# A change to a kernel

A Trainium2 kernel in raw Bass. Each change is traced through the code before it is run; then its result is given, and at the end why.

## The inputs

The reference program's inputs, by name, type and shape:

~~~text
x: float32 [32, 32, 128]
cond_64: float32 [32, 64]
L0_cond_wt: float32 [8, 128]
L0_cond_wg: float32 [8, 64]
L0_cond_w_gate: float32 [8, 128, 64]
L0_cond_w_up: float32 [8, 128, 64]
L0_cond_w_down: float32 [8, 64, 128]
L0_cond_sw_gate: float32 [128, 128]
L0_cond_sw_up: float32 [128, 128]
L0_cond_sw_down: float32 [128, 128]
L0_ffn_ln1_w: float32 [128]
L0_ffn_ln1_b: float32 [128]
L0_ffn_in_proj_w: float32 [384, 128]
L0_ffn_in_proj_b: float32 [384]
L0_ffn_out_proj_w: float32 [128, 128]
L0_ffn_out_proj_b: float32 [128]
L0_ffn_ln2_w: float32 [128]
L0_ffn_ln2_b: float32 [128]
L0_ffn_router_w: float32 [8, 128]
L0_ffn_w1: float32 [8, 128, 256]
L0_ffn_w2: float32 [8, 256, 128]
~~~

## The kernel

This version passes the check below. Parts that the changes do not touch are left out, as marked.

~~~python
from contextlib import ExitStack
import concourse.bass as bass
from concourse import mybir
F32 = mybir.dt.float32
F32R = mybir.dt.float32r
I32 = mybir.dt.int32
U32 = mybir.dt.uint32
ALU = mybir.AluOpType
ACT = mybir.ActivationFunctionType
AX_X = mybir.AxisListType.X
P = 128
HALVES = 2
BATCH = 32
SEQ = 32
D = 128
GROUPS = 4
GB = 4
N = GROUPS * P
NB = GROUPS * GB
E = 8
M = 64
CB = E * M // P + 1
ROUTED = CB - 1
SHARED = CB - 1
F = 256
FB = E * F // P
LAG = 3
HEADS = 16
HD = D // HEADS
HG = 4
RT = HEADS // HG
EPS = 1e-5
LEAK = 0.01
MASKED = -1e30
RSQRT_SEED = 0x5F3759DF
ROW_BQ, ROW_BK, ROW_BV, ROW_LN1W, ROW_LN1B, ROW_LN2W, ROW_LN2B = range(7)
ROW_WT, ROW_ROUTER, ROWS = 7, 15, 23
GROW_WG, GROWS = 32, 40
def build(nc, x, cond, wt, wg, w_gate, w_up, w_down, sw_gate, sw_up, sw_down, ln1_w, ln1_b, in_w, in_b,
          out_w, out_b, ln2_w, ln2_b, router_w, w1, w2, out):
    with ExitStack() as ctx:
        def sb(name, shape, dt=F32):
            return ctx.enter_context(nc.sbuf_tensor(name, shape, dt))
        def bank(name):
            return ctx.enter_context(nc.psum_tensor(name, [P, N], F32))
        def sem(name):
            return ctx.enter_context(nc.semaphore(name))
        b_h0 = bank("b_h0")
        b_h1 = bank("b_h1")
        b_w = bank("b_w")
        b_y = bank("b_y")
        b_s0 = bank("b_s0")
# ... lines 53 to 62 stand in the diff
        cols = sb("cols", [P, ROWS])
        gcols = sb("gcols", [P, GROWS])
        cond4 = sb("cond4", [P, GB, SEQ])
        bias_k = sb("bias_k", [P, HG])
        wgate = sb("wgate", [P, CB, P])
        wup = sb("wup", [P, CB, P])
        wdown = sb("wdown", [P, CB, D])
        wgate_h, wgate_l = sb("wgate_h", [P, CB, P], F32R), sb("wgate_l", [P, CB, P], F32R)
        wup_h, wup_l = sb("wup_h", [P, CB, P], F32R), sb("wup_l", [P, CB, P], F32R)
        proj = sb("proj", [P, 4, D])
        projT = sb("projT", [P, 4, D])
        qkT_h, qkT_l = sb("qkT_h", [P, 2, D], F32R), sb("qkT_l", [P, 2, D], F32R)
# ... lines 75 to 78 left out
        w2_h, w2_l = sb("w2_h", [P, FB, D], F32R), sb("w2_l", [P, FB, D], F32R)
        ident = sb("ident", [P, P])
# ... lines 81 to 84 left out
        headmask = sb("headmask", [P, HG])
        vmask = sb("vmask", [P, HG, HD])
        sel_r = sb("sel_r", [2 * E, E, P], F32R)
        selp_r = sb("selp_r", [2 * E, ROUTED, P], F32R)
        expert = sb("expert", [P, E])
        xT = sb("xT", [P, HALVES, N])
        xT_h, xT_l = sb("xT_h", [P, HALVES, N], F32R), sb("xT_l", [P, HALVES, N], F32R)
        gate_s = sb("gate_s", [P, 2, N])
        leaky = sb("leaky", [P, 2, N])
        gu = sb("gu", [P, 2, N])
        wb_s = sb("wb_s", [P, 2, N])
        mid = sb("mid", [P, 2, N])
        y_tok = sb("y_tok", [P, HALVES, GROUPS, D])
        hn = sb("hn", [P, 2, GROUPS, D])
        hT = sb("hT", [P, 2, N])
        hT_h, hT_l = sb("hT_h", [P, N], F32R), sb("hT_l", [P, N], F32R)
        h2_h, h2_l = sb("h2_h", [P, HALVES, N], F32R), sb("h2_l", [P, HALVES, N], F32R)
        qT = sb("qT", [P, N])
        kx = sb("kx", [P, HG, N])
        vc = sb("vc", [P, NB, RT, HD])
        vx = sb("vx", [P, NB, RT, HG, HD])
        mx = sb("mx", [P, RT, GROUPS * HG])
        prob = sb("prob", [P, RT, N])
        sel = prob[0:2 * E, 0:2].rearrange("k r (e p) -> k (r e) p", p=P)
        probT = sb("probT", [P, RT, N])
        psum = sb("psum", [P, GROUPS, RT, HG])
        rsum = sb("rsum", [P, GROUPS * HEADS])
        att = wup[:, 0:GROUPS]
        attT = wgate[:, 0:GROUPS].rearrange("p g q -> p (g q)")
        x1_tok = sb("x1_tok", [P, HALVES, GROUPS, D])
        p_h, p_l = sb("p_h", [P, LAG, N], F32R), sb("p_l", [P, LAG, N], F32R)
        gel = w1_s[:, 0:FB // 2].rearrange("p (s b) q -> p s (b q)", s=2)
        pm = w1_s[:, FB // 2:FB].rearrange("p (s b) q -> p s (b q)", s=2)
        yT = w2_s[:, 0:GROUPS].rearrange("p b q -> p (b q)")
# ... lines 119 to 125 stand in the diff
        rs = sb("rs", [P, 4, GROUPS])
        expo = sb("expo", [P, GROUPS, E])
# ... lines 128 to 135 left out
        pool_const, pool_chain, pool_mid, pool_yb, pool_vx, pool_xo, pool_lo, pool_w1, pool_w2 = (
            sem(s) for s in ("pool_const", "pool_chain", "pool_mid", "pool_yb", "pool_vx", "pool_xo",
                             "pool_lo", "pool_w1", "pool_w2"))
        act_cols, act_x, act_proj, act_g, act_wb, act_gT, act_y, act_hT, act_qk, act_exp, act_pT = (
            sem(s) for s in ("act_cols", "act_x", "act_proj", "act_g", "act_wb", "act_gT", "act_y", "act_hT",
# ... lines 141 to 149 stand in the diff
        pe_x, pe_cols, pe_proj, pe_g, pe_u, pe_wb, pe_down, pe_log, pe_gT, pe_hT = (
            sem(s) for s in ("pe_x", "pe_cols", "pe_proj", "pe_g", "pe_u", "pe_wb", "pe_down", "pe_log",
                             "pe_gT", "pe_hT"))
# ... lines 153 to 159 stand in the diff
        block = ctx.enter_context(nc.Block())
        def tile_rows(ap, c, b):
# ... lines 162 to 193 left out
        def _(pool):
            chain = [0]
            def link(ins):
                chain[0] += 1
                ins.then_inc(pool_chain, 1)
                pool.wait_ge(pool_chain, chain[0])
# ... lines 200 to 215 left out
            link(pool.memset(vmask[:], 1.0))
            link(pool.affine_select(out=vmask[:], in_=vmask[:], compare_op=ALU.is_ge, fill=0.0, base=0,
# ... lines 218 to 244 stand in the diff
                pool.tensor_tensor(x_tok[:, c], x_tok[:, c], x1_tok[:, c], ALU.add).then_inc(pool_xo, 1)
            def ffn_low(c, i):
                k = FB * c + i
                pool.wait_ge(dve_ph, k + 1)
                if k >= LAG:
                    pool.wait_ge(pe_y, k - LAG + 1)
                pool.tensor_tensor(p_l[:, k % LAG], pm[:, k % 2], p_h[:, k % LAG].bitcast(F32),
                                   ALU.subtract).then_inc(pool_lo, 1)
            def weight_low(which, i):
                full, high, low, src, dst = ((w1_s, w1_h, w1_l, act_w1, pool_w1), (w2_s, w2_h, w2_l, act_w2, pool_w2))[which]
# ... lines 255 to 279 stand in the diff
                ffn_low(1, i)
        @block.scalar
        def _(act):
            act.dma_start(wgate[:, SHARED, :], sw_gate).then_inc(ld_shared, 16)
# ... lines 284 to 302 stand in the diff
            def route_T(j):
                act.wait_ge(pe_gT, j + 1)
                nc.scalar.copy(gT[:, GT_SLOT[j]], b_rt[j][0:2 * E, :]).then_inc(act_gT, 1)
# ... lines 306 to 308 left out
            def norm_T(j):
                slot = j // HALVES
                w, b = ((ROW_LN1W, ROW_LN1B), (ROW_LN2W, ROW_LN2B))[slot]
                act.wait_ge(pe_hT, j + 1)
# ... lines 313 to 349 stand in the diff
                act.wait_ge(pe_h, k + 1)
                if k == 0:
                    act.wait_ge(pool_w1, FB // 4)
                if k >= 2:
                    act.wait_ge(dve_pm, k - 1)
                nc.scalar.activation(gel[:, k % 2], b_h[c][i % len(b_h[c])][:], ACT.Gelu).then_inc(act_gel, 1)
            def y_out(c):
# ... lines 357 to 363 stand in the diff
            x_in(0)
            for high, full, ld in ((wgate_h, wgate, ld_gate), (wup_h, wup, ld_up)):
# ... lines 366 to 372 left out
            def w_high(which, i):
                high, full, ld, done = ((w1_h, w1_s, ld_w1, act_w1), (w2_h, w2_s, ld_w2, act_w2))[which]
                if i == 0:
                    act.wait_ge(ld, 16)
                nc.scalar.copy(high[:, 4 * i:4 * i + 4], full[:, 4 * i:4 * i + 4]).then_inc(done, 1)
# ... lines 378 to 382 left out
            x_in(1)
            act.wait_ge(pe_proj, 1)
# ... lines 385 to 432 stand in the diff
            route_T(3)
            y_out(0)
# ... lines 435 to 438 left out
        def _(dve):
            chain = [0]
            def link(ins):
                chain[0] += 1
                ins.then_inc(dve_chain, 1)
                dve.wait_ge(dve_chain, chain[0])
# ... lines 445 to 454 left out
            def route(j):
# ... lines 456 to 474 left out
                for t in range(2):
                    ins = dve.tensor_tensor(rt[:, 1 + t], ex, wide(topi[:, :, t]), ALU.is_equal)
# ... lines 477 to 493 left out
            def gate_up(c, n):
                k = CB * c + n
                dve.wait_ge(act_g, k + 1)
# ... lines 497 to 510 stand in the diff
                    dve.wait_ge(act_y, c + 1)
# ... lines 512 to 535 stand in the diff
                dve.wait_ge(act_hT, j + 1)
                if j == 1:
                    dve.wait_ge(pe_k, 1)
                dve.tensor_copy(high, hT[:, j // HALVES]).then_inc(dve_hh, 1)
                dve.wait_ge(dve_hh, j + 1)
# ... lines 541 to 547 stand in the diff
                dve.tensor_tensor(prob[:, r].rearrange("p (q t) -> p q t", t=SEQ), s,
                                  mx[:, r].unsqueeze(2).broadcast_to([P, GROUPS * HG, SEQ]),
                                  ALU.subtract).then_inc(dve_dif, 1)
            def soft_sum(c, r):
                dve.wait_ge(act_exp, RT * c + r + 1)
                dve.tensor_reduce(psum[:, :, r], prob[:, r].rearrange("p (g h t) -> p g h t", g=GROUPS, h=HG),
                                  AX_X, ALU.add).then_inc(dve_sum, 1)
            def attend(c):
                dve.wait_ge(dve_sum, RT * (c + 1))
                link(dve.reciprocal(rsum[:], psum[:].rearrange("p g r h -> p (g r h)")))
                dve.wait_ge(pe_pv, RT * (c + 1))
# ... lines 559 to 571 stand in the diff
                k = FB * c + i
                dve.wait_ge(act_gel, k + 1)
# ... lines 574 to 580 left out
                if k >= LAG:
                    dve.wait_ge(pe_y, k - LAG + 1)
                dve.tensor_copy(p_h[:, k % LAG], pm[:, k % 2]).then_inc(dve_ph, 1)
# ... lines 584 to 590 stand in the diff
            w_low(0)
            w_low(1)
# ... lines 593 to 602 left out
            dve.wait_ge(dve_const, E + 5)
            gate_up(0, 0)
            route(0)
# ... lines 606 to 652 stand in the diff
                ffn(1, i)
                if i == 1:
# ... lines 655 to 657 left out
        def _(pe):
            def three(dst, wh, wl, xh, xl, first, last, before_low=None):
                pe.matmul(dst, wh, xh, start=first, stop=False)
                pe.matmul(dst, wl, xh, start=False, stop=False)
                if before_low:
                    pe.wait_ge(*before_low)
                return pe.matmul(dst, wh, xl, start=False, stop=last)
# ... lines 665 to 671 stand in the diff
                if k < 2:
                    pe.wait_ge(dve_w, 2 * k + 2)
                if n == 0:
                    pe.wait_ge(dve_xh, c + 1)
                if k >= 1:
                    pe.wait_ge(act_g, k)
                three(b_h0[:], wgate_h[:, j], wgate_l[:, j], xT_h[:, c], xT_l[:, c], True, True,
                      (dve_x, c + 1) if n == 0 else None).then_inc(pe_g, 1)
                if k >= 1:
# ... lines 681 to 691 stand in the diff
                if n == 0:
                    pe.wait_ge(dve_gu, CB * c + 1)
                    if c == 0:
                        pe.wait_ge(ld_down, 32)
# ... lines 696 to 703 stand in the diff
                ins.then_inc(pe_down, 1)
            def cond_logits(c):
# ... lines 706 to 715 stand in the diff
                pe.wait_ge(act_cols, 3)
                pe.matmul(b_t[:, 0:E], cond4[:].rearrange("k b s -> k (b s)"), gcols[:, GROW_WG:GROWS],
                          start=True, stop=True).then_inc(pe_lg, 1)
            def route_T(j):
                pe.wait_ge(dve_split, j + 1)
                for g in range(GROUPS):
# ... lines 722 to 755 stand in the diff
                ch = slice(r * HG * HD, (r + 1) * HG * HD)
# ... lines 757 to 763 left out
            def prob_T(c, r):
                pe.wait_ge(act_exp, RT * c + r + 1)
                if r == 0:
                    pe.wait_ge(act_v, c + 1)
# ... lines 768 to 801 stand in the diff
                ins.then_inc(pe_log, 1)
            def ffn_up(c, i):
                k = FB * c + i
                banks = b_h[c]
                if c == 0:
                    if i % 4 == 0:
# ... lines 808 to 819 stand in the diff
            def ffn_weights(c, e):
# ... lines 821 to 828 stand in the diff
                          stop=True).then_inc(pe_wb, 1)
            def ffn_down(c, i):
                k = FB * c + i
                pe.wait_ge(dve_ph, k + 1)
# ... lines 833 to 848 stand in the diff
            block_up(0, 0)
# ... lines 850 to 860 left out
            for k in range(4):
                ins = pe.transpose(b_o[:, k * P:(k + 1) * P], proj[:, k], ident[:])
            ins.then_inc(pe_proj, 1)
# ... lines 864 to 935 stand in the diff
                if i == FB + 1:
# ... lines 937 to 969 left out
~~~

## The check

Each version is built for the chip and then run in the instruction-level simulator with its race detector on. The run must end, and the outputs must be finite and agree with the reference within bounds. A version can fail by a data race, a semaphore race, a deadlock, NaN or inf, wrong values, a read of memory that it has not written, or a refusal by the build. The simulator fills memory that was never written with NaN and refuses most reads of bytes that still belong to an earlier tile.

## Change 1, to the kernel above

~~~diff
--- before.py
+++ after.py
@@ -53,10 +53,12 @@
         b_s1 = bank("b_s1")
         b_t = bank("b_t")
         b_o = bank("b_o")
-        b_s = [b_s0, b_s1]
-        b_h = [[b_h0, b_h1], [b_h0, b_h1, b_s0, b_s1]]
-        b_we = [[b_w], [b_w, b_t]]
-        b_rt = [b_w, b_w, b_w, b_s0]
+        b_s = [[b_s0, b_s1], [b_h0, b_h1]]
+        b_tr = [b_t, b_w]
+        b_ov = [b_o, b_y]
+        b_h = [[b_s0, b_s1], [b_h1, b_s0, b_s1, b_h0]]
+        b_we = [[b_t, b_h0], [b_w, b_t]]
+        b_rt = [b_w, b_o, b_t, b_w]
         x_tok = sb("x_tok", [P, HALVES, GROUPS, D])
         rows = sb("rows", [ROWS, D])
         grows = sb("grows", [GROWS, D])
@@ -119,7 +121,7 @@
         o_tok = w2_s[:, GROUPS:3 * GROUPS].rearrange("p (c g) h -> p c g h", c=HALVES)
         stat6 = sb("stat6", [P, GROUPS, 6])
         stat2 = sb("stat2", [P, GROUPS, 2])
-        lnw = sb("lnw", [P, 3, GROUPS])
+        lnw = sb("lnw", [P, 4, GROUPS])
         top = sb("top", [P, GROUPS, E])
         topi = sb("topi", [P, GROUPS, E], U32)
         rt = sb("rt", [P, 5, GROUPS, E])
@@ -141,9 +143,9 @@
                              "act_qk", "act_exp", "act_pT"))
         act_aT, act_re, act_gel, act_yT, act_w1, act_w2, act_wh = (
             sem(s) for s in ("act_aT", "act_re", "act_gel", "act_yT", "act_w1", "act_w2", "act_wh"))
-        dve_chain, dve_const, dve_xh, dve_x, dve_w, dve_gu, dve_split, dve_ld, dve_hn = (
+        dve_chain, dve_const, dve_xh, dve_x, dve_w, dve_gu, dve_split, dve_ld = (
             sem(s) for s in ("dve_chain", "dve_const", "dve_xh", "dve_x", "dve_w", "dve_gu", "dve_split",
-                             "dve_ld", "dve_hn"))
+                             "dve_ld"))
         dve_hh, dve_hl, dve_kx, dve_dif, dve_att, dve_x1, dve_pm, dve_ph, dve_out, dve_qk = (
             sem(s) for s in ("dve_hh", "dve_hl", "dve_kx", "dve_dif", "dve_att", "dve_x1", "dve_pm", "dve_ph",
                              "dve_out", "dve_qk"))
@@ -153,7 +155,8 @@
         pe_q, pe_k, pe_v, pe_s, pe_pT, pe_pv, pe_sum, pe_aT, pe_o, pe_h, pe_y, pe_yT = (
             sem(s) for s in ("pe_q", "pe_k", "pe_v", "pe_s", "pe_pT", "pe_pv", "pe_sum", "pe_aT", "pe_o",
                              "pe_h", "pe_y", "pe_yT"))
-        act_v, dve_sum, act_lg, pe_lg = sem("act_v"), sem("dve_sum"), sem("act_lg"), sem("pe_lg")
+        act_v, act_lg, act_hn, dve_sum, dve_mid, dve_st, pe_lg, pool_rs = (
+            sem(s) for s in ("act_v", "act_lg", "act_hn", "dve_sum", "dve_mid", "dve_st", "pe_lg", "pool_rs"))
         st_out = sem("st_out")
         GT_SLOT = [0, 0, 1, 0]
         ORDER = [SHARED, 0, 1, 2, 3]
@@ -218,27 +221,40 @@
                                     pattern=[[-SEQ, HG], [0, HD]], channel_multiplier=1))
             pool.affine_select(out=vmask[:], in_=vmask[:], compare_op=ALU.is_ge, fill=0.0, base=SEQ - 1,
                                pattern=[[SEQ, HG], [0, HD]], channel_multiplier=-1).then_inc(pool_const, 1)
-            def mids(c, n):
-                k, s = ROUTED * c + n, n % 2
-                pool.wait_ge(dve_gu, CB * c + n + 2)
-                pool.wait_ge(act_wb, k + 1)
-                if k >= 2:
-                    pool.wait_ge(pe_down, CB * (c if n >= 2 else c - 1) + (n if n >= 2 else n + 4))
-                pool.tensor_tensor(mid[:, s], gu[:, (n + 1) % 2], wb_s[:, s], ALU.mult).then_inc(pool_mid, 1)
+            def mids(n):
+                k, s = CB + n + 1, n % 2
+                pool.wait_ge(dve_gu, k + 1)
+                pool.wait_ge(act_wb, n + 1)
+                if n == 0:
+                    pool.wait_ge(dve_mid, ROUTED)
+                pool.wait_ge(pe_down, CB + n if n >= 2 else n + 4)
+                pool.tensor_tensor(mid[:, s], gu[:, k % 2], wb_s[:, s], ALU.mult).then_inc(pool_mid, 1)
+            def norm_scale(j):
+                pool.wait_ge(dve_st, j + 1)
+                v, y, t, nb = (lnw[:, i] for i in range(4))
+                link(pool.tensor_scalar(v, stat2[:, :, 1], EPS, None, ALU.add))
+                link(pool.tensor_scalar(y.bitcast(I32), v.bitcast(I32), -0.5, float(RSQRT_SEED), ALU.mult, ALU.add))
+                for _step in range(3):
+                    link(pool.tensor_tensor(t, y, y, ALU.mult))
+                    link(pool.tensor_tensor(t, t, v, ALU.mult))
+                    link(pool.tensor_scalar(t, t, -0.5, 1.5, ALU.mult, ALU.add))
+                    link(pool.tensor_tensor(y, t, y, ALU.mult))
+                link(pool.tensor_tensor(nb, stat2[:, :, 0], y, ALU.mult))
+                pool.tensor_scalar(nb, nb, -1.0, None, ALU.mult).then_inc(pool_rs, 1)
             def residual_bias(c):
                 pool.wait_ge(act_y, c + 1)
                 if c == 0:
                     pool.wait_ge(ld_proj, 48)
-                pool.wait_ge(dve_hn, c + 1)
+                pool.wait_ge(act_hn, c + 1)
                 pool.tensor_tensor(y_tok[:, c], y_tok[:, c], bo[:].unsqueeze(1).broadcast_to([P, GROUPS, D]),
                                    ALU.add).then_inc(pool_yb, 1)
-            def spread_values(c):
-                pool.wait_ge(act_v, c + 1)
+            def spread_values(c, r):
+                if r == 0:
+                    pool.wait_ge(act_v, c + 1)
                 if c:
-                    pool.wait_ge(pe_pv, RT * c)
-                v = vc[:].rearrange("p b r d -> p (b r) d").unsqueeze(2).broadcast_to([P, NB * RT, HG, HD])
-                pool.tensor_tensor(vx[:].rearrange("p b r h d -> p (b r) h d"), v,
-                                   vmask[:].unsqueeze(1).broadcast_to([P, NB * RT, HG, HD]),
+                    pool.wait_ge(pe_pv, r + 1)
+                pool.tensor_tensor(vx[:, :, r], vc[:, :, r].unsqueeze(2).broadcast_to([P, NB, HG, HD]),
+                                   vmask[:].unsqueeze(1).broadcast_to([P, NB, HG, HD]),
                                    ALU.mult).then_inc(pool_vx, 1)
             def residual_in(c):
                 pool.wait_ge(dve_x1, c + 1)
@@ -255,25 +271,30 @@
                 pool.wait_ge(src, i + 1)
                 b = slice(4 * i, 4 * i + 4)
                 pool.tensor_tensor(low[:, b], full[:, b], high[:, b].bitcast(F32), ALU.subtract).then_inc(dst, 1)
+            for which in range(2):
+                for n in range(FB // 4):
+                    if (which, n) == (1, 2):
+                        norm_scale(0)
+                    weight_low(which, n)
             for n in range(ROUTED):
-                mids(0, n)
-            weight_low(0, 0)
-            residual_bias(0)
-            weight_low(0, 1)
-            for n in range(ROUTED):
-                mids(1, n)
-                if n == 0:
-                    spread_values(0)
-                if n == 1:
-                    weight_low(0, 2)
+                mids(n)
+                if n < 2:
+                    spread_values(0, 2 * n)
+                    spread_values(0, 2 * n + 1)
                 if n == 2:
-                    weight_low(0, 3)
-            for n in range(FB // 4):
-                weight_low(1, n)
+                    residual_bias(0)
+            norm_scale(1)
+            spread_values(1, 0)
+            spread_values(1, 1)
+            norm_scale(2)
+            spread_values(1, 2)
+            spread_values(1, 3)
             residual_bias(1)
             residual_in(0)
-            spread_values(1)
-            for i in range(FB):
+            ffn_low(0, 0)
+            ffn_low(0, 1)
+            norm_scale(3)
+            for i in range(2, FB):
                 ffn_low(0, i)
             residual_in(1)
             for i in range(FB):
@@ -284,19 +305,27 @@
             act.dma_start(wup[:, SHARED, :], sw_up).then_inc(ld_shared, 16)
             def x_in(c):
                 act.wait_ge(pe_x, c + 1)
-                nc.scalar.copy(xT[:, c], b_s[c][:]).then_inc(act_x, 1)
+                nc.scalar.copy(xT[:, c], b_s[0][c][:]).then_inc(act_x, 1)
             def gate_copy(c, n):
                 k = CB * c + n
                 act.wait_ge(pe_g, k + 1)
                 if k >= 2:
                     act.wait_ge(dve_gu, k - 1)
                 nc.scalar.copy(gate_s[:, k % 2], b_h0[:]).then_inc(act_g, 1)
-            def weights_copy(c, n):
-                k = ROUTED * c + n
-                act.wait_ge(pe_wb, k + 1)
-                if k >= 2:
-                    act.wait_ge(pool_mid, k - 1)
+            def weights_copy(n):
+                act.wait_ge(pe_wb, ROUTED + n + 1)
+                if n >= 2:
+                    act.wait_ge(pool_mid, n - 1)
                 nc.scalar.copy(wb_s[:, n % 2], b_w[:]).then_inc(act_wb, 1)
+            def norm_apply(j):
+                slot, c = j // HALVES, j % HALVES
+                act.wait_ge(pool_rs, j + 1)
+                if c:
+                    act.wait_ge(pe_hT, j)
+                for g in range(GROUPS):
+                    ins = nc.scalar.activation(hn[:, slot, g], (y_tok, x1_tok)[slot][:, c, g], ACT.Identity,
+                                               scale=lnw[:, 1, g:g + 1], bias=lnw[:, 3, g:g + 1])
+                ins.then_inc(act_hn, 1)
             def route_exp(j, scale):
                 act.wait_ge(dve_ld, j + 1)
                 nc.scalar.activation(expo[:], rt[:, 0], ACT.Exp, scale=scale).then_inc(act_re, 1)
@@ -313,37 +342,37 @@
                 if j % HALVES:
                     act.wait_ge(dve_hl, j)
                     act.wait_ge(*((pe_v, 1) if slot == 0 else (pe_log, 3)))
-                nc.scalar.activation(hT[:, slot], b_t[:], ACT.Identity, scale=cols[:, w:w + 1],
+                nc.scalar.activation(hT[:, slot], b_tr[j % HALVES][:], ACT.Identity, scale=cols[:, w:w + 1],
                                      bias=cols[:, b:b + 1]).then_inc(act_hT, 1)
             def qk_copy(c):
                 act.wait_ge(pe_q, c + 1)
                 if c:
                     act.wait_ge(pe_s, RT * c)
-                nc.scalar.activation(qT[:], b_s0[:], ACT.Identity, scale=1.0,
+                nc.scalar.activation(qT[:], b_s[c][0][:], ACT.Identity, scale=1.0,
                                      bias=cols[:, ROW_BQ:ROW_BQ + 1])
                 act.wait_ge(pe_k, c + 1)
-                for h in range(HG):
-                    ins = nc.scalar.activation(kx[:, h], b_s1[:], ACT.Identity, scale=headmask[:, h:h + 1],
+                for h in range(HG // 2):
+                    ins = nc.scalar.activation(kx[:, h], b_s[c][1][:], ACT.Identity, scale=headmask[:, h:h + 1],
                                                bias=bias_k[:, h:h + 1])
                 ins.then_inc(act_qk, 1)
             def v_copy(c):
                 act.wait_ge(pe_v, c + 1)
                 if c:
-                    act.wait_ge(pool_vx, c)
-                nc.scalar.copy(vc[:].rearrange("p b r d -> p (b r d)"), b_t[:]).then_inc(act_v, 1)
+                    act.wait_ge(pool_vx, RT * c)
+                nc.scalar.copy(vc[:].rearrange("p b r d -> p (b r d)"), b_tr[c][:]).then_inc(act_v, 1)
             def soft_exp(c, r):
                 act.wait_ge(dve_dif, RT * c + r + 1)
                 nc.scalar.activation(prob[:, r], prob[:, r], ACT.Exp, scale=HD ** -0.5).then_inc(act_exp, 1)
             def prob_T(c, r):
                 act.wait_ge(pe_pT, RT * c + r + 1)
                 if c:
-                    act.wait_ge(pe_pv, RT * c)
-                nc.scalar.copy(probT[:, r], b_t[:]).then_inc(act_pT, 1)
+                    act.wait_ge(pe_pv, r + 1)
+                nc.scalar.copy(probT[:, r], b_tr[c][:]).then_inc(act_pT, 1)
             def att_T(c):
                 act.wait_ge(pe_aT, c + 1)
                 if c:
                     act.wait_ge(pe_o, c)
-                nc.scalar.activation(attT, b_s0[:], ACT.Identity, scale=1.0,
+                nc.scalar.activation(attT, b_s[c][0][:], ACT.Identity, scale=1.0,
                                      bias=cols[:, ROW_BV:ROW_BV + 1]).then_inc(act_aT, 1)
             def gelu(c, i):
                 k = FB * c + i
@@ -357,7 +386,7 @@
                 act.wait_ge(pe_y, FB * (c + 1))
                 if c:
                     act.wait_ge(pe_yT, c)
-                nc.scalar.copy(yT[:], b_y[:]).then_inc(act_yT, 1)
+                nc.scalar.copy(yT[:], b_ov[c][:]).then_inc(act_yT, 1)
             act.wait_ge(ld_shared, 32)
             for high, full in ((wgate_h, wgate), (wup_h, wup)):
                 nc.scalar.copy(high[:, SHARED], full[:, SHARED]).then_inc(act_wh, 1)
@@ -385,48 +414,65 @@
             nc.scalar.copy(projT[:].rearrange("p k h -> p (k h)"), b_o[:]).then_inc(act_proj, 1)
             gate_copy(0, 2)
             route_T(0)
-            for n in range(ROUTED):
-                weights_copy(0, n)
-                if n + 3 < CB:
-                    gate_copy(0, n + 3)
-                w_high(0, n)
+            w_high(0, 0)
+            w_high(0, 1)
+            gate_copy(0, 3)
+            w_high(0, 2)
+            w_high(0, 3)
+            gate_copy(0, 4)
+            w_high(1, 0)
+            w_high(1, 1)
             gate_copy(1, 0)
+            w_high(1, 2)
+            w_high(1, 3)
+            gate_copy(1, 1)
             y_copy(0)
+            gate_copy(1, 2)
+            route_exp(1, 0.5)
+            norm_apply(0)
             norm_T(0)
-            route_exp(1, 0.5)
-            gate_copy(1, 1)
+            route_T(1)
             qk_copy(0)
+            weights_copy(0)
+            gate_copy(1, 3)
             v_copy(0)
-            route_T(1)
-            weights_copy(1, 0)
-            gate_copy(1, 2)
-            for i in range(FB // 4):
-                w_high(1, i)
-            for r in range(RT):
-                soft_exp(0, r)
-                if r < 3:
-                    weights_copy(1, r + 1)
-                prob_T(0, r)
-                if r < 2:
-                    gate_copy(1, r + 3)
+            weights_copy(1)
+            soft_exp(0, 0)
+            soft_exp(0, 1)
+            gate_copy(1, 4)
+            weights_copy(2)
+            prob_T(0, 0)
+            soft_exp(0, 2)
+            weights_copy(3)
+            prob_T(0, 1)
+            soft_exp(0, 3)
             y_copy(1)
+            prob_T(0, 2)
+            prob_T(0, 3)
+            norm_apply(1)
             norm_T(1)
             att_T(0)
             qk_copy(1)
+            v_copy(1)
+            norm_apply(2)
+            soft_exp(1, 0)
             norm_T(2)
-            v_copy(1)
+            soft_exp(1, 1)
+            prob_T(1, 0)
+            soft_exp(1, 2)
+            prob_T(1, 1)
             route_exp(2, 1.0)
-            for r in range(RT):
-                soft_exp(1, r)
-                if r == 1:
-                    route_T(2)
+            soft_exp(1, 3)
+            route_T(2)
+            prob_T(1, 2)
+            prob_T(1, 3)
             for i in range(FB):
                 gelu(0, i)
-                if 1 <= i < 5:
-                    prob_T(1, i - 1)
-                if i == 7:
+                if i == 0:
                     att_T(1)
-                if i == 12:
+                if i == 3:
+                    norm_apply(3)
+                if i == 4:
                     norm_T(3)
             route_exp(3, 1.0)
             gelu(1, 0)
@@ -497,14 +543,20 @@
                 g = gate_s[:, k % 2]
                 link(dve.scalar_tensor_tensor(leaky[:, k % 2], g, LEAK, g, ALU.mult, ALU.max))
                 dve.wait_ge(pe_u, k + 1)
-                if c and n < 2:
-                    dve.wait_ge(pool_mid, ROUTED * c)
-                elif n == 2:
+                if n == 2:
                     dve.wait_ge(pe_down, CB * c + 1)
-                elif n > 2:
-                    dve.wait_ge(pool_mid, ROUTED * c + n - 2)
-                dve.tensor_tensor(gu[:, n % 2], leaky[:, k % 2], b_h1[:], ALU.mult).then_inc(dve_gu, 1)
-            def norm(j):
+                elif c and n > 2:
+                    dve.wait_ge(pool_mid, n - 2)
+                elif k > 2:
+                    dve.wait_ge(dve_mid, k - 2)
+                dve.tensor_tensor(gu[:, k % 2], leaky[:, k % 2], b_h1[:], ALU.mult).then_inc(dve_gu, 1)
+            def mids(n):
+                dve.wait_ge(dve_gu, n + 2)
+                dve.wait_ge(pe_wb, n + 1)
+                if n >= 2:
+                    dve.wait_ge(pe_down, n)
+                dve.tensor_tensor(mid[:, n % 2], gu[:, (n + 1) % 2], b_w[:], ALU.mult).then_inc(dve_mid, 1)
+            def norm_stats(j):
                 slot, c = j // HALVES, j % HALVES
                 src = (y_tok, x1_tok)[slot][:, c]
                 if slot == 0:
@@ -512,24 +564,20 @@
                 for g in range(GROUPS):
                     ins = dve.bn_stats(stat6[:, g], src[:, g])
                 link(ins)
+                if j:
+                    dve.wait_ge(pool_rs, j)
+                    dve.wait_ge(act_hn, j)
                 for g in range(GROUPS):
                     ins = dve.bn_aggr(stat2[:, g], stat6[:, g])
-                link(ins)
-                v, y, t = (lnw[:, i] for i in range(3))
-                link(dve.tensor_scalar(v, stat2[:, :, 1], EPS, None, ALU.add))
-                link(dve.tensor_scalar(t.bitcast(I32), v.bitcast(I32), 1, None, ALU.arith_shift_right))
-                link(dve.tensor_scalar(y.bitcast(I32), t.bitcast(I32), -1.0, float(RSQRT_SEED), ALU.mult, ALU.add))
-                for _step in range(3):
-                    link(dve.tensor_tensor(t, y, y, ALU.mult))
-                    link(dve.scalar_tensor_tensor(t, t, -0.5, v, ALU.mult, ALU.mult))
-                    link(dve.scalar_tensor_tensor(y, t, 1.5, y, ALU.add, ALU.mult))
+                ins.then_inc(dve_st, 1)
+            def k_copy(c):
+                dve.wait_ge(pe_k, c + 1)
                 if c:
-                    dve.wait_ge(pe_hT, j)
-                for g in range(GROUPS):
-                    ins = dve.tensor_scalar(hn[:, slot, g], src[:, g], stat2[:, g, 0:1], y[:, g:g + 1],
-                                            ALU.subtract, ALU.mult)
-                ins.then_inc(dve_hn, 1)
-                dve.wait_ge(dve_hn, j + 1)
+                    dve.wait_ge(pe_s, RT * c)
+                for h in range(HG // 2, HG):
+                    ins = dve.tensor_scalar(kx[:, h], b_s[c][1][:], headmask[:, h:h + 1], bias_k[:, h:h + 1],
+                                            ALU.mult, ALU.add)
+                ins.then_inc(dve_kx, 1)
             def norm_split(j):
                 high, low = ((hT_h[:], hT_l[:]), (hT_h[:], hT_l[:]),
                              (h2_h[:, 0], h2_l[:, 0]), (h2_h[:, 1], h2_l[:, 1]))[j]
@@ -541,7 +589,7 @@
                 dve.tensor_tensor(low, hT[:, j // HALVES], high.bitcast(F32), ALU.subtract).then_inc(dve_hl, 1)
             def soft_max(c, r):
                 dve.wait_ge(pe_s, RT * c + r + 1)
-                s = b_s[r % 2][:].rearrange("p (q t) -> p q t", t=SEQ)
+                s = b_s[c][r % 2][:].rearrange("p (q t) -> p q t", t=SEQ)
                 link(dve.tensor_reduce(mx[:, r], s, AX_X, ALU.max))
                 if c:
                     dve.wait_ge(pe_pT, RT * (c - 1) + r + 1)
@@ -559,13 +607,13 @@
                 if c:
                     dve.wait_ge(pe_aT, c)
                 dve.tensor_tensor(att.rearrange("p g (n d) -> p (g n) d", d=HD),
-                                  b_o[:].rearrange("p (q d) -> p q d", d=HD),
+                                  b_ov[c][:].rearrange("p (q d) -> p q d", d=HD),
                                   rsum[:].unsqueeze(2).broadcast_to([P, GROUPS * HEADS, HD]),
                                   ALU.mult).then_inc(dve_att, 1)
             def residual(c):
                 dve.wait_ge(pe_o, c + 1)
                 dve.wait_ge(pool_yb, c + 1)
-                dve.tensor_tensor(x1_tok[:, c], b_s1[:].rearrange("p (g h) -> p g h", h=D), y_tok[:, c],
+                dve.tensor_tensor(x1_tok[:, c], b_s[c][1][:].rearrange("p (g h) -> p g h", h=D), y_tok[:, c],
                                   ALU.add).then_inc(dve_x1, 1)
                 dve.wait_ge(dve_x1, c + 1)
             def ffn(c, i):
@@ -584,7 +632,7 @@
             def finish(c):
                 dve.wait_ge(pe_yT, c + 1)
                 dve.wait_ge(pool_xo, c + 1)
-                dve.tensor_tensor(o_tok[:, c], b_o[:].rearrange("p (g h) -> p g h", h=D), x_tok[:, c],
+                dve.tensor_tensor(o_tok[:, c], b_ov[c][:].rearrange("p (g h) -> p g h", h=D), x_tok[:, c],
                                   ALU.add).then_inc(dve_out, 1)
             for e in range(E):
                 dve.memset(expert[:, e:e + 1], float(e)).then_inc(dve_const, 1)
@@ -606,47 +654,59 @@
             gate_up(0, 1)
             x_split(1)
             gate_up(0, 2)
+            mids(0)
+            gate_up(0, 3)
+            mids(1)
+            gate_up(0, 4)
             dve.wait_ge(act_proj, 1)
             dve.tensor_copy(qkT_h[:], projT[:, 0:2]).then_inc(dve_qk, 1)
+            mids(2)
+            gate_up(1, 0)
             dve.wait_ge(dve_qk, 1)
             dve.tensor_tensor(qkT_l[:], projT[:, 0:2], qkT_h[:].bitcast(F32), ALU.subtract).then_inc(dve_qk, 1)
             dve.wait_ge(act_cols, 3)
             dve.tensor_scalar(bias_k[:], headmask[:], cols[:, ROW_BK:ROW_BK + 1], None, ALU.mult).then_inc(dve_qk, 1)
-            gate_up(0, 3)
-            gate_up(0, 4)
-            gate_up(1, 0)
-            norm(0)
+            dve.wait_ge(dve_qk, 3)
+            mids(3)
+            gate_up(1, 1)
+            norm_stats(0)
+            route(1)
             norm_split(0)
-            route(1)
-            gate_up(1, 1)
             gate_up(1, 2)
-            for r in range(RT):
-                soft_max(0, r)
-                if r < 2:
-                    gate_up(1, 3 + r)
-                if r >= 1:
-                    soft_sum(0, r - 1)
-            norm(1)
+            k_copy(0)
+            gate_up(1, 3)
+            soft_max(0, 0)
+            soft_max(0, 1)
+            gate_up(1, 4)
+            soft_sum(0, 0)
+            soft_max(0, 2)
+            soft_sum(0, 1)
+            soft_max(0, 3)
+            soft_sum(0, 2)
+            norm_stats(1)
             soft_sum(0, 3)
             attend(0)
             norm_split(1)
+            k_copy(1)
             residual(0)
-            norm(2)
+            norm_stats(2)
+            soft_max(1, 0)
+            soft_max(1, 1)
             norm_split(2)
-            soft_max(1, 0)
+            soft_sum(1, 0)
+            soft_max(1, 2)
             route(2)
-            for r in range(1, RT):
-                soft_max(1, r)
+            soft_sum(1, 1)
+            soft_max(1, 3)
+            soft_sum(1, 2)
+            soft_sum(1, 3)
+            attend(1)
             for i in range(FB):
                 ffn(0, i)
-                if 1 <= i < 5:
-                    soft_sum(1, i - 1)
+                if i == 1:
+                    residual(1)
+                    norm_stats(3)
                 if i == 5:
-                    attend(1)
-                if i == 8:
-                    residual(1)
-                    norm(3)
-                if i == 12:
                     norm_split(3)
             route(3)
             for i in range(FB):
@@ -665,7 +725,7 @@
             def x_T(c):
                 pe.wait_ge(ld_x[c], 16 * GB)
                 for g in range(GROUPS):
-                    ins = pe.transpose(b_s[c][:, g * P:(g + 1) * P], x_tok[:, c, g], ident[:])
+                    ins = pe.transpose(b_s[0][c][:, g * P:(g + 1) * P], x_tok[:, c, g], ident[:])
                 ins.then_inc(pe_x, 1)
             def block_up(c, n):
                 k, j = CB * c + n, ORDER[n]
@@ -681,11 +741,15 @@
                     pe.wait_ge(dve_gu, k)
                 three(b_h1[:], wup_h[:, j], wup_l[:, j], xT_h[:, c], xT_l[:, c], True, True).then_inc(pe_u, 1)
             def weights_up(c, n):
-                k, j = ROUTED * c + n, ORDER[n + 1]
+                j = ORDER[n + 1]
                 if n == 0:
                     pe.wait_ge(act_gT, c + 1)
+                elif c == 0:
+                    pe.wait_ge(dve_mid, n)
                 else:
-                    pe.wait_ge(act_wb, k)
+                    pe.wait_ge(act_wb, n)
+                if c and n == 0:
+                    pe.wait_ge(dve_mid, ROUTED)
                 pe.matmul(b_w[:], selp_r[:, j], gT[:, 0], start=True, stop=True).then_inc(pe_wb, 1)
             def block_down(c, n):
                 j = ORDER[n]
@@ -696,8 +760,8 @@
                     else:
                         pe.wait_ge(act_y, c)
                 else:
-                    pe.wait_ge(pool_mid, ROUTED * c + n)
-                src = gu[:, 0] if n == 0 else mid[:, (n - 1) % 2]
+                    pe.wait_ge((dve_mid, pool_mid)[c], n)
+                src = gu[:, CB * c % 2] if n == 0 else mid[:, (n - 1) % 2]
                 for g in range(GROUPS):
                     ins = pe.matmul(b_y[:, g * D:(g + 1) * D], src[:, g * P:(g + 1) * P], wdown[:, j],
                                     start=(n == 0 and g == 0), stop=(n == CB - 1), skip_group_check=True)
@@ -706,10 +770,10 @@
                 if c == 0:
                     pe.wait_ge(act_cols, 1)
                 else:
-                    pe.wait_ge(act_wb, ROUTED * c)
+                    pe.wait_ge(act_proj, 1)
                 pe.wait_ge(act_x, c + 1)
                 for g in range(GROUPS):
-                    ins = pe.matmul(b_w[:, g * E:(g + 1) * E], xT[:, c, g * P:(g + 1) * P],
+                    ins = pe.matmul(b_rt[c][:, g * E:(g + 1) * E], xT[:, c, g * P:(g + 1) * P],
                                     cols[:, ROW_WT:ROW_WT + E], start=True, stop=True)
                 ins.then_inc(pe_log, 1)
             def condition_logits():
@@ -722,34 +786,35 @@
                     ins = pe.transpose(b_rt[j][0:2 * E, g * P:(g + 1) * P], wsplit[:, g].bitcast(F32), ident[:])
                 ins.then_inc(pe_gT, 1)
             def norm_T(j):
-                pe.wait_ge(dve_hn, j + 1)
-                pe.wait_ge(*((act_lg, 1), (act_pT, RT), (act_hT, 2), (act_pT, 2 * RT))[j])
-                for g in range(GROUPS):
-                    ins = pe.transpose(b_t[:, g * P:(g + 1) * P], hn[:, j // HALVES, g], ident[:])
+                pe.wait_ge(act_hn, j + 1)
+                pe.wait_ge(*((act_lg, 1), (act_wb, ROUTED), (act_pT, RT), (act_pT, 2 * RT))[j])
+                for g in range(GROUPS):
+                    ins = pe.transpose(b_tr[j % HALVES][:, g * P:(g + 1) * P], hn[:, j // HALVES, g], ident[:])
                 ins.then_inc(pe_hT, 1)
             def qk(c):
                 pe.wait_ge(dve_qk, 2)
                 pe.wait_ge(dve_hh, c + 1)
-                pe.wait_ge(*((act_x, 2), (act_aT, 1))[c])
-                three(b_s0[:], qkT_h[:, 0], qkT_l[:, 0], hT_h[:], hT_l[:], True, True,
+                pe.wait_ge(*((act_x, 2), (act_g, 2 * CB))[c])
+                three(b_s[c][0][:], qkT_h[:, 0], qkT_l[:, 0], hT_h[:], hT_l[:], True, True,
                       (dve_hl, c + 1)).then_inc(pe_q, 1)
                 if c:
-                    pe.wait_ge(dve_x1, c)
-                three(b_s1[:], qkT_h[:, 1], qkT_l[:, 1], hT_h[:], hT_l[:], True, True).then_inc(pe_k, 1)
+                    pe.wait_ge(dve_gu, 2 * CB)
+                three(b_s[c][1][:], qkT_h[:, 1], qkT_l[:, 1], hT_h[:], hT_l[:], True, True).then_inc(pe_k, 1)
             def values_up(c):
-                pe.wait_ge(act_hT, (1, 3)[c])
+                pe.wait_ge(act_hT, c + 1)
                 wv = projT[:, 2].rearrange("p (r h d) -> p h r d", r=RT, h=HG)
                 for b in range(NB):
                     for h in range(HG):
-                        ins = pe.matmul(b_t[h * SEQ:(h + 1) * SEQ, b * RT * HD:(b + 1) * RT * HD],
+                        ins = pe.matmul(b_tr[c][h * SEQ:(h + 1) * SEQ, b * RT * HD:(b + 1) * RT * HD],
                                         hT[:, 0, b * SEQ:(b + 1) * SEQ], wv[:, h], start=True, stop=True)
                 ins.then_inc(pe_v, 1)
             def scores(c, r):
                 if r == 0:
                     pe.wait_ge(act_qk, c + 1)
+                    pe.wait_ge(dve_kx, c + 1)
                 elif r >= 2:
                     pe.wait_ge(dve_dif, RT * c + r - 1)
-                dst = b_s[r % 2]
+                dst = b_s[c][r % 2]
                 pe.matmul(dst[:], ident_r[:].rearrange("k b s -> k (b s)"),
                           causal_r[:].unsqueeze(1).broadcast_to([SEQ, GROUPS * HG, SEQ]),
                           start=True, stop=False, skip_group_check=True)
@@ -768,34 +833,35 @@
                 else:
                     pe.wait_ge(act_pT, RT * c + r)
                 for g in range(GROUPS):
-                    ins = pe.transpose(b_t[:, g * P:(g + 1) * P], prob[:, r, g * P:(g + 1) * P], ident[:])
+                    ins = pe.transpose(b_tr[c][:, g * P:(g + 1) * P], prob[:, r, g * P:(g + 1) * P], ident[:])
                 ins.then_inc(pe_pT, 1)
             def values(c, r):
                 pe.wait_ge(act_pT, RT * c + r + 1)
+                pe.wait_ge(pool_vx, RT * c + r + 1)
                 if r == 0:
-                    pe.wait_ge(pool_vx, c + 1)
-                    pe.wait_ge(*((act_proj, 1), (dve_att, 1))[c])
+                    pe.wait_ge(*((dve_split, 2), (act_y, 2))[c])
+                    if c == 0:
+                        pe.wait_ge(act_gT, 2)
                 w = HG * HD
                 for g in range(GROUPS):
                     for b in range(GB):
                         q = g * GB + b
-                        ins = pe.matmul(b_o[b * SEQ:(b + 1) * SEQ, g * D + r * w:g * D + (r + 1) * w],
+                        ins = pe.matmul(b_ov[c][b * SEQ:(b + 1) * SEQ, g * D + r * w:g * D + (r + 1) * w],
                                         probT[:, r, q * SEQ:(q + 1) * SEQ], vx[:, q, r], start=True, stop=True)
                 ins.then_inc(pe_pv, 1)
             def att_T(c):
                 pe.wait_ge(dve_att, c + 1)
                 for g in range(GROUPS):
-                    ins = pe.transpose(b_s0[:, g * P:(g + 1) * P], att[:, g], ident[:])
+                    ins = pe.transpose(b_s[c][0][:, g * P:(g + 1) * P], att[:, g], ident[:])
                 ins.then_inc(pe_aT, 1)
             def project(c):
                 pe.wait_ge(act_aT, c + 1)
                 for g in range(GROUPS):
-                    ins = pe.matmul(b_s1[:, g * D:(g + 1) * D], attT[:, g * P:(g + 1) * P], projT[:, 3],
+                    ins = pe.matmul(b_s[c][1][:, g * D:(g + 1) * D], attT[:, g * P:(g + 1) * P], projT[:, 3],
                                     start=True, stop=True)
                 ins.then_inc(pe_o, 1)
             def ffn_logits(c):
                 pe.wait_ge(act_hT, c + 3)
-                pe.wait_ge(*((act_wb, ROUTED * HALVES), (act_aT, HALVES))[c])
                 for g in range(GROUPS):
                     ins = pe.matmul(b_rt[HALVES + c][:, g * E:(g + 1) * E], hT[:, 1, g * P:(g + 1) * P],
                                     cols[:, ROW_ROUTER:ROW_ROUTER + E], start=True, stop=True)
@@ -808,12 +874,10 @@
                         pe.wait_ge(pool_w1, i // 4 + 1)
                 if i == 0:
                     pe.wait_ge(dve_hh, c + 3)
-                    if c == 0:
-                        pe.wait_ge(act_g, CB * HALVES)
-                        pe.wait_ge(dve_gu, CB * HALVES)
-                if c and i < len(banks):
-                    pe.wait_ge(*((act_gel, FB - 1), (act_gel, FB), (act_gT, 4), (dve_x1, HALVES))[i])
-                elif i >= len(banks):
+                if i < len(banks):
+                    pe.wait_ge(*((act_aT, 1), (dve_x1, 1))[i] if c == 0 else
+                               ((dve_x1, HALVES), (act_gel, FB - 1), (act_gel, FB), (dve_pm, FB))[i])
+                else:
                     pe.wait_ge(act_gel, k - len(banks) + 1)
                 three(banks[i % len(banks)][:], w1_h[:, i], w1_l[:, i], h2_h[:, c], h2_l[:, c], True, True,
                       (dve_hl, c + 3) if i == 0 else None).then_inc(pe_h, 1)
@@ -821,8 +885,10 @@
                 banks = b_we[c]
                 if e == 0:
                     pe.wait_ge(act_gT, HALVES + c + 1)
-                if c and e < len(banks):
-                    pe.wait_ge(*((dve_pm, FB), (act_hT, 4))[e])
+                if (c, e) == (0, 1):
+                    pe.wait_ge(act_aT, HALVES)
+                elif (c, e) == (1, 1):
+                    pe.wait_ge(dve_pm, FB - 2)
                 elif e >= len(banks):
                     pe.wait_ge(dve_pm, FB * c + 2 * (e - len(banks)) + 2)
                 pe.matmul(banks[e % len(banks)][:], sel_r[:, e], gT[:, GT_SLOT[HALVES + c]], start=True,
@@ -833,16 +899,13 @@
                 if c == 0 and i % 4 == 0:
                     pe.wait_ge(pool_w2, i // 4 + 1)
                 if i == 0:
-                    pe.wait_ge(*((act_y, HALVES) if c == 0 else (act_yT, c)))
-                three(b_y[:], w2_h[:, i], w2_l[:, i], p_h[:, k % LAG], p_l[:, k % LAG], i == 0, i == FB - 1,
+                    pe.wait_ge(dve_att, c + 1)
+                three(b_ov[c][:], w2_h[:, i], w2_l[:, i], p_h[:, k % LAG], p_l[:, k % LAG], i == 0, i == FB - 1,
                       (pool_lo, k + 1)).then_inc(pe_y, 1)
             def y_T(c):
                 pe.wait_ge(act_yT, c + 1)
-                pe.wait_ge(dve_att, HALVES)
-                if c:
-                    pe.wait_ge(dve_out, c)
-                for g in range(GROUPS):
-                    ins = pe.transpose(b_o[:, g * P:(g + 1) * P], yT[:, g * P:(g + 1) * P], ident[:])
+                for g in range(GROUPS):
+                    ins = pe.transpose(b_ov[c][:, g * P:(g + 1) * P], yT[:, g * P:(g + 1) * P], ident[:])
                 ins.then_inc(pe_yT, 1)
             pe.wait_ge(pool_const, 1)
             x_T(0)
@@ -864,72 +927,82 @@
             block_up(0, 2)
             route_T(0)
             weights_up(0, 0)
+            cond_logits(1)
             block_up(0, 3)
             block_down(0, 1)
             weights_up(0, 1)
             block_up(0, 4)
             block_down(0, 2)
             weights_up(0, 2)
+            block_up(1, 0)
             block_down(0, 3)
             weights_up(0, 3)
-            block_up(1, 0)
+            block_up(1, 1)
             block_down(0, 4)
-            cond_logits(1)
-            block_up(1, 1)
+            block_down(1, 0)
+            block_up(1, 2)
             norm_T(0)
-            block_down(1, 0)
+            route_T(1)
             qk(0)
+            weights_up(1, 0)
+            block_up(1, 3)
             values_up(0)
-            route_T(1)
-            weights_up(1, 0)
-            block_up(1, 2)
+            weights_up(1, 1)
             scores(0, 0)
             scores(0, 1)
             block_down(1, 1)
-            weights_up(1, 1)
-            for r in range(RT):
-                prob_T(0, r)
-                if r < 2:
-                    block_up(1, r + 3)
-                    scores(0, r + 2)
-                if r < 3:
-                    block_down(1, r + 2)
-                if r < 2:
-                    weights_up(1, r + 2)
-                values(0, r)
+            block_up(1, 4)
+            weights_up(1, 2)
+            prob_T(0, 0)
+            scores(0, 2)
+            block_down(1, 2)
+            weights_up(1, 3)
+            values(0, 0)
+            prob_T(0, 1)
+            scores(0, 3)
+            block_down(1, 3)
+            values(0, 1)
+            block_down(1, 4)
+            prob_T(0, 2)
+            values(0, 2)
+            prob_T(0, 3)
+            values(0, 3)
             norm_T(1)
             att_T(0)
+            qk(1)
             project(0)
-            qk(1)
-            norm_T(2)
-            ffn_logits(0)
-            ffn_up(0, 0)
-            ffn_up(0, 1)
             values_up(1)
             scores(1, 0)
             scores(1, 1)
+            norm_T(2)
+            prob_T(1, 0)
+            scores(1, 2)
+            values(1, 0)
+            ffn_logits(0)
+            prob_T(1, 1)
+            scores(1, 3)
+            values(1, 1)
+            ffn_up(0, 0)
             route_T(2)
             ffn_weights(0, 0)
-            scores(1, 2)
-            scores(1, 3)
+            prob_T(1, 2)
+            values(1, 2)
+            prob_T(1, 3)
+            ffn_up(0, 1)
+            values(1, 3)
+            att_T(1)
             for i in range(2, FB + LAG):
+                if i == 3:
+                    project(1)
                 if i < FB:
                     ffn_up(0, i)
                     if i % 2 == 0:
                         ffn_weights(0, i // 2)
                 if i >= LAG:
                     ffn_down(0, i - LAG)
-                if 2 <= i < 6:
-                    prob_T(1, i - 2)
-                if 3 <= i < 7:
-                    values(1, i - 3)
+                if i == 6:
+                    norm_T(3)
                 if i == 8:
-                    att_T(1)
-                if i == 9:
-                    project(1)
-                if i == 13:
-                    norm_T(3)
-                if i == 15:
                     ffn_logits(1)
                 if i == FB:
                     ffn_up(1, 0)
~~~

### Trace

1. The diff in order.
   - Banks: `b_s` becomes per half, `b_tr=[b_t,b_w]`, `b_ov=[b_o,b_y]`; `b_h`, `b_we`, `b_rt` are remapped. `lnw` gains a row.
   - Semaphores: `dve_hn` goes; `act_hn`, `dve_mid`, `dve_st`, `pool_rs` arrive.
   - Pool: `mids` serves half 1 only; `norm_scale` is new; `spread_values` is per `r`.
   - ACT: `norm_apply` is new; `qk_copy` fills only `kx` heads 0-1.
   - DVE: `mids` for half 0, `norm_stats`, and `k_copy` for heads 2-3. `gu` is indexed by `k%2`.
   - PE: new waits, and `values`, `ffn_*`, `y_T` use the new banks. All four queues are reordered.

2. Does `gu[:, k % 2]` lose a live block?
   - k=2 waits `pe_down`≥1, the reader of k=0. k=3 and 4 wait `dve_mid` 1 and 2, the readers of k=1 and 2.
   - k=5 (c=1, n=0) waits `dve_mid` 3, whose `mids(2)` reads k=3, slot 1. k=6 waits 4.
   - k=7 waits `pe_down` 6, which is `block_down(1,0)` reading `gu[:, 5%2]`. k=8 and 9 wait `pool_mid` 1 and 2.
   - Every reuse is held.

3. Can `mid` be overwritten early? DVE `mids(2)` waits `pe_down` 2, when `block_down(0,1)` has read slot 0. Pool `mids(0)` waits 4 and `mids(1)` waits 5, the last half-0 readers; `mids(2)` waits 7 and `mids(3)` waits 8. `wb_s` reuse waits `pool_mid` n-1. These close.

4. Bank `b_w`. `weights_up(0,n)` waits `dve_mid` n. `weights_up(1,0)` waits `dve_mid` 4, and later trips wait `act_wb` n. `norm_T(1)` waits `act_wb` 4, `values_up(1)` waits `act_hT` 2, `prob_T(1,0)` waits `act_v` 2, `norm_T(3)` waits `act_pT` 8, and `ffn_logits(1)` waits `act_hT` 4. `ffn_weights(1,0)` waits `act_gT` 4. Each previous reader is covered.

5. Banks `b_o`, `b_y` and `b_t`.
   - `cond_logits(1)` enters `b_o` after `act_proj` 1. `route_T(1)` follows `dve_split` 2, and `values(0,0)` waits `act_gT` 2.
   - `values(1,0)` enters `b_y` after `act_y` 2. `ffn_down` waits `dve_att` c+1, and `y_T` waits `act_yT`.
   - `norm_T(2)` enters `b_t` after `act_pT` 4, then `act_hT` 3, `dve_split` 3 and `act_gT` 3 follow in turn. `ffn_weights(1,1)` waits `dve_pm` 14, after expert 6 (i=12, 13).
   - All ordered.

6. Banks of `ffn_up`. Half 0: `b_s0` after `act_aT` 1, `b_s1` after `dve_x1` 1. Half 1: `b_h1` after `dve_x1` 2, `b_s0` after gelu 15, `b_s1` after gelu 16, `b_h0` after `dve_pm` 16 (expert 7). `ffn_weights(0,1)` enters `b_h0` after `act_aT` 2. Closed.

7. Is the Pool normalisation legal and right? `norm_scale` touches only SBUF. The seed is bits*(-0.5)+0x5F3759DF; fp32 rounding costs a few low bits and three Newton steps recover them. `nb = -mean*y`, so `scale*x+nb` is (x-mean)*y. `stat2` rewriting waits `pool_rs` j and `act_hn` j; `lnw` row 3 is written before `act_hn` uses it. In-place `residual_bias` waits `act_hn` c+1. `hn` reuse waits `pe_hT` j. Sound.

8. Can the queues lock?
   - Early part: `block_down(0,4)` needs `dve_mid` 4. `mids(3)` needs `pe_wb` 4 and `pe_down` 3, both issued earlier on PE.
   - Middle: ACT `weights_copy(3)` needs `weights_up(1,3)`, behind `block_down(1,2)`, which needs `pool_mid` 2. Pool `mids(1)` needs `act_wb` 2, issued earlier on ACT.
   - Late: ACT `norm_T(3)` after `gelu(0,4)` needs PE at i=6. There `ffn_up(0,6)` needs gelu 5 and `ffn_down(0,3)` needs `pool_lo` 4. Pool reaches that after `norm_scale(3)`, fed by DVE `norm_stats(3)` after `ffn(0,1)`; `residual(1)` needs `project(1)` at i=3.
   - No cycle appears in the printed lines.

9. Who reads the key bank, and when? PE writes `b_s[c][1]` and increments `pe_k`. ACT runs `act.wait_ge(pe_k, c + 1)`, then `nc.scalar.activation(kx[:, h], b_s[c][1][:], ...)` for h=0,1. DVE runs `dve.wait_ge(pe_k, c + 1)`, then `dve.tensor_scalar(kx[:, h], b_s[c][1][:], ...)` for h=2,3. The SBUF destinations are disjoint, and `scores` waits both `act_qk` and `dve_kx`, so the later PE write is safe.

10. Does something separate the two readers? For c=0 both engines are released by `pe_k` 1 on `b_s1`. DVE's preceding `gate_up(1,2)` depends on `gate_copy(1,2)`, which ACT issues well before `qk_copy(0)`, so it does not place DVE after ACT's reads. ACT waits on nothing from `k_copy`; `act_qk` is awaited only by PE. `pe_s` 4 in `k_copy(1)` concerns the old `kx` readers. For c=1 both are released by `pe_k` 2 on `b_h1`. Both reads span 128 partitions and 512 columns, that is every quadrant of one bank.

11. Does read against read matter? The Trainium skill's PSUM page says two engines on one bank and quadrant at once raise a collision, ScalarE read with VectorE read included, and colliding reads may return wrong data. The before code had all four heads on ACT, so this pair is new. A detector that flags only pairs with a write would let it through.

12. Everything else traced is ordered. The unordered ACT and DVE reads of `b_s[c][1]` form a bank conflict, released by the same semaphore value in both halves. The forecast is a reported race on that bank, with doubt about whether the detector counts two reads.

Verdict before the run: it fails with a data race (chance of passing: 45 in 100).

### Result

The version failed with a data race.

~~~text
PsumBankConflict: PSUM bank conflict (core 0): Activation READ(b_s1) and the earlier DVE READ(b_s1) both use PSUM bank 5, partitions 0-31, and nothing orders them: the earlier instruction is DVE instruction #98 and engine Activation is only synchronized with DVE instructions through #94.
Prior Instruction I-872 : DVE TensorScalarPtr out=[dt.float32@kx_set+1536:[[2048, 128], [1, 512]]] in=[dt.float32@b_s1_set:[[512, 128], [1, 512]], dt.float32@headmask_set+3:[[4, 128], [1, 1]], dt.float32@bias_k_set+3:[[4, 128], [1, 1]]] op0=AluOpType.mult reverse0=False op1=AluOpType.add reverse1=False apply_transpose=False is_tensor_scalar_addr=False is_scalar_tensor_tensor=False is_tensor_tensor_scan=False negate_second_output=False  update:S[dve_kx]++1
Current Instruction I-478 : ACT Activation wait:S[pe_k]>=1 out=[dt.float32@kx_set:[[2048, 128], [1, 512]]] in=[dt.float32@b_s1_set:[[512, 128], [1, 512]], dt.float32@bias_k_set:[[4, 128], [1, 1]], dt.float32@headmask_set:[[4, 128], [1, 1]], 0] func=ActivationFunctionType.Identity 
~~~

## Trying a fix

Steps 10 and 11 found this fault: Activation I-478, kx head 0, and DVE I-872, kx head 3 at offset 1536, read b_s1 after `pe_k`. Activation is synchronized through DVE #94, short of #98. `k_copy` must wait for `act_qk` in both halves.

~~~diff
--- before.py
+++ after.py
@@ -573,4 +573,5 @@
             def k_copy(c):
                 dve.wait_ge(pe_k, c + 1)
+                dve.wait_ge(act_qk, c + 1)
                 if c:
                     dve.wait_ge(pe_s, RT * c)
~~~

`act_qk` rises on the last ACT head of each half, so both key banks are read one engine at a time. No cycle appears: `qk_copy(0)` needs DVE through `norm_split(0)` and `route(1)`, `qk_copy(1)` only through `attend(0)` and `norm_split(1)`, all earlier than the matching `k_copy`. `scores` still waits for both. The remaining risk is a fault later in the reordered queues that this early stop hid, or one in left-out lines. Chance of passing: 79 in 100.

The patched version passed the check.

The pass confirms that `act_qk` orders both reads of `b_s[c][1]` with no deadlock; the patched version was not run on a chip. The patch cures the fault and keeps the split of heads, but gives up the overlap of the two engines on the key bank. The c=1 wait was not tested alone. The forecast's "only" is false: `qk(1)` also has `pe.wait_ge(dve_gu, 2 * CB)`, met by `gate_up(1, 4)`, still earlier than `k_copy(1)`.

## Why change 1 failed

Deciding rule, from the message and the Trainium skill's PSUM page: two engines on one bank and quadrant need an order, reads included. Before the change ACT alone read the keys, in `for h in range(HG)`, so the key reads came from one engine. The page measured ScalarE read against VectorE read raising `PSUM_COLLISION`, with mostly wrong data, so on a chip the result would be at risk when the reads overlap.

The trace in hindsight. The forecast was right. Steps 9 and 10 decided it and hold. The doubt left open in step 11, whether a detector counts two reads, is settled: the message reports READ against READ. The reported pair is c=0 on `b_s1`; the c=1 pair on `b_h1` was never reported, since the failing run named only the first, and the patched version orders both. Steps 5 and 6 rest partly on left-out lines, since the DVE read of the `b_we` banks behind `dve_pm` and the body behind `act_y` are not printed. The patched version passed, so the check found no second fault.

To carry over. When work on one PSUM bank is split between two engines, check that waits, direct or through another engine, order their accesses wherever they touch the same 32-partition quadrant of the bank, even if both only read and their destinations are disjoint.
